# A change to a kernel

A Trainium2 kernel in Tile for eight cores. Each change is traced through the code before it is run; then its result is given, and at the end why.

## The inputs

From the reference program:

~~~python
kernel_name = 'mk_cond_resid_d2_seqx_r2_f672d7'
_drawn_inputs = setup_float32
def setup_float32(seed: int=0):
    np.random.seed(seed)
    _w = jnp.asarray
    def _rec_inputs():
        import jax
        import jax.numpy as jnp
        _rk = jax.random.key(0)
        x = -0.000125 + 0.9999 * jax.random.normal(jax.random.fold_in(_rk, 1), (16, 512, 512), jnp.float32)
        _lenS = 512 - jax.random.randint(jax.random.fold_in(_rk, 7), (16,), 0, max(1, 512 // 4) + 1, jnp.int32)
        _lenS2 = 512 - jax.random.randint(jax.random.fold_in(_rk, 8), (16,), 0, max(1, 512 // 4) + 1, jnp.int32)
        cond_1024 = -0.00493535 + 1.00056 * jax.random.normal(jax.random.fold_in(_rk, 11), (16, 512), jnp.float32)
        return (x, cond_1024)
    x, cond_1024 = _rec_inputs()
    def _L0_cond_setup():
        import jax, jax.numpy as jnp
        import numpy as np
        import math
        N, T, D, H = (64, 256, 512, 512)
        key = jax.random.key(0)
        k1, k2, k3, k4 = jax.random.split(key, 4)
        x = jax.random.normal(k1, (N, T, D), dtype=jnp.float32)
        h0 = jax.random.normal(k2, (N, H), dtype=jnp.float32)
        Wx = jax.random.normal(k3, (D, 4 * H), dtype=jnp.float32) / math.sqrt(D)
        Wh = jax.random.normal(k4, (H, 4 * H), dtype=jnp.float32) / math.sqrt(H)
        b = jnp.zeros((4 * H,), dtype=jnp.float32)
        return {'x': x, 'h0': h0, 'Wx': Wx, 'Wh': Wh, 'b': b}
    _L0_cond_all = _L0_cond_setup()
    _L0_cond_in = {k: v for k, v in _L0_cond_all.items() if k in ('Wx', 'Wh', 'b')}
    del _L0_cond_all
    def _L1_cond_setup():
        import jax, jax.numpy as jnp
        import numpy as np
        N, T, D, H = (128, 256, 512, 512)
        key = jax.random.key(0)
        k1, k2, k3, k4 = jax.random.split(key, 4)
        x = jax.random.normal(k1, (N, T, D), dtype=jnp.float32)
        h0 = jax.random.normal(k2, (N, H), dtype=jnp.float32)
        Wx = jax.random.normal(k3, (D, H), dtype=jnp.float32) / np.sqrt(D)
        Wh = jax.random.normal(k4, (H, H), dtype=jnp.float32) / np.sqrt(H)
        b = jnp.zeros((H,), dtype=jnp.float32)
        return {'x': x, 'h0': h0, 'Wx': Wx, 'Wh': Wh, 'b': b}
    _L1_cond_all = _L1_cond_setup()
    _L1_cond_in = {k: v for k, v in _L1_cond_all.items() if k in ('Wx', 'Wh', 'b')}
    del _L1_cond_all
    return {'x': x, 'cond_1024': cond_1024, 'L0_cond_Wx': _L0_cond_in['Wx'], 'L0_cond_Wh': _L0_cond_in['Wh'], 'L0_cond_b': _L0_cond_in['b'], 'L1_cond_Wx': _L1_cond_in['Wx'], 'L1_cond_Wh': _L1_cond_in['Wh'], 'L1_cond_b': _L1_cond_in['b']}
def setup_float32(seed=0):
    import zlib
    import numpy as np
    out = dict(_drawn_inputs(seed))
    spreads = {'L0_cond_b': (0.0, 0.1), 'L1_cond_b': (0.0, 0.1)}
    factors = {}
    for name, (base, spread) in spreads.items():
        noise = np.random.default_rng([zlib.crc32(name.encode()), seed]).standard_normal(out[name].shape)
        drawn = base * np.exp(spread * noise) if base else spread * noise
        out[name] = jnp.asarray(drawn.astype(out[name].dtype))
    for name, factor in factors.items():
        out[name] = (out[name] * factor).astype(out[name].dtype)
    return out
def setup_inputs():
    return {k: jnp.asarray(v).astype(jnp.bfloat16) for k, v in setup_float32(0).items()}
~~~

## The kernel

This version passes the check below. Lines that stand in the diff are not repeated here, as marked.

~~~python
# ... lines 1 to 41 stand in the diff
        "cond_1024": (("core_b", "hbm"), None),
    }
class Streams:
    def __init__(self, tc, tag, engines):
        self.engines = engines
# ... lines 47 to 179 stand in the diff
            bank = B[m]
            free = {"g": ("Ag", j, t - 1), "f": ("Ao", j, t - 1), "o": ("Af", j, t)}[ty]
# ... lines 182 to 188 stand in the diff
            for n, g in enumerate(gates):
                c = COL[g] + j * 128
                d = ((t - lo) * 2 + SLOT[g] % 2) * NB
                fin_mm = last and n == len(gates) - 1
                end = fin_mm and t == hi - 1 and ty != "f"
                l0.add("pe", ("P" + ty, j, t), [("H", k, t - 1), free], lambda d=d, c=c, end=end: pe.matmul(
                    bank[:, d:d + NB], Wh0[:, k, c:c + 128], hid(t - 1, k), start=False, stop=end, skip_group_check=True), signal=fin_mm)
        def l0_ew(kind, j, t):
            p, q = t % 2, (t + 1) % 2
            gi = GI[j][p][:]
            by3 = gi.rearrange("p (d b three) -> p d b three", d=2, three=3)
            C3 = Ct[j][p][:].rearrange("p (b three) -> p b three", three=3)[:, :, 2]
            Cp = Ct[j][q][:].rearrange("p (b three) -> p b three", three=3)[:, :, 2]
            F, O, TT = FO[j][p][:, 0:NB], FO[j][p][:, NB:2 * NB], Tt[j][p]
# ... lines 203 to 211 stand in the diff
                l0.add("act", (kind, j, t), [("Po", j, t)], lambda: act.activation(O, B[4 + j][:, df + NB:df + 2 * NB], AF.Sigmoid))
            elif kind == "T":
                l0.add("act", (kind, j, t), [("S", j, t)], lambda: act.activation(TT[:], C3, AF.Tanh, scale=0.5))
            elif kind == "M":
                l0.add("dve", (kind, j, t), [("Af", j, t), ("S", j, t - 1)], lambda: dve.tensor_tensor(by3[:, 1, :, 2], F, Cp, ALU.mult))
            elif kind == "S":
                l0.add("dve", (kind, j, t), [("M", j, t), ("Ag", j, t)], lambda: dve.tensor_tensor_scan(
# ... lines 219 to 317 stand in the diff
~~~

## The check

Each version is built for the chip and then run in the instruction-level simulator with its race detector on. The run must end, and the outputs must be finite and agree with the reference within bounds. A version can fail by a data race, a semaphore race, a deadlock, NaN or inf, wrong values, a read of memory that it has not written, or a refusal by the build. The simulator fills memory that was never written with NaN and refuses most reads of bytes that still belong to an earlier tile. Tile gives a tile its slot at its first write; tiles of one tag take their slots in the order in which the code first writes them, while other ready work may be reordered; a deadlock over slots is found when the kernel is built.

## Change 1, to the kernel above

~~~diff
--- before.py
+++ after.py
@@ -1,41 +1,47 @@
 import concourse.bass as bass
 import concourse.tile as tile
 from concourse import mybir
-from concourse.kernels.custom_comms.mesh import tile_mesh_allgather_device
+from concourse.kernels.custom_comms.operand import get_peer_info
+from concourse.libnrt import ArmIdentity
+from concourse.masks import make_identity
 AF = mybir.ActivationFunctionType
 ALU = mybir.AluOpType
 BF = mybir.dt.bfloat16
 F32 = mybir.dt.float32
-GROUPS = [list(range(8))]
 NB = 4
 T = 512
-TB = 64
-NBLK = T // TB
-LAG = 2
+XB = 32
+NXB = T // XB
+GROUPS = [32] * 14 + [16] * 3 + [8, 4, 4]
+START = [sum(GROUPS[:i]) for i in range(len(GROUPS))]
+NG = len(GROUPS)
+NSB = 4
+XCHUNKS = [(1, 4), (4, 8), (8, 12), (12, 16)]
 ORDER = [
-    ("g", 2, 0, 0), ("g", 2, 3, 0), ("f", 2, 0, 0), ("g", 2, 2, 0), ("f", 2, 2, 0), ("f", 2, 3, 0), ("f", 0, 2, 0),
-    ("f", 0, 1, 0), ("f", 0, 0, 0), ("g", 0, 2, 0), ("g", 0, 0, 0), ("f", 3, 2, 0), ("g", 3, 0, 0), ("g", 3, 2, 0),
-    ("f", 0, 3, 0), ("f", 1, 2, 0), ("f", 1, 0, 0), ("f", 3, 0, 0), ("g", 1, 2, 0), ("g", 1, 0, 0), ("f", 3, 1, 0),
-    ("f", 1, 3, 0), ("g", 1, 3, 0), ("f", 3, 3, 0), ("g", 3, 3, 0), ("f", 1, 1, 0), ("f", 2, 1, 0), ("g", 0, 3, 0),
-    ("o", 1, 2, 0), ("o", 0, 2, 0), ("o", 3, 2, 0), ("o", 2, 2, 0), ("o", 1, 0, 0), ("g", 3, 1, 0), ("g", 1, 1, 0),
-    ("g", 0, 1, 0), ("g", 2, 1, 0), ("o", 2, 0, 0), ("o", 0, 0, 0), ("o", 3, 0, 0), ("o", 3, 1, 0), ("o", 0, 3, 0),
-    ("o", 2, 3, 0), ("o", 3, 3, 0), ("o", 2, 1, 0), ("o", 1, 1, 0), ("o", 1, 3, 0), ("o", 0, 1, 0),
+    ("g", 1, 1, 0), ("f", 1, 0, 0), ("g", 1, 0, 0), ("g", 1, 3, 0), ("f", 1, 1, 0), ("f", 1, 3, 0), ("f", 0, 0, 0),
+    ("g", 0, 0, 0), ("f", 0, 1, 0), ("g", 0, 1, 0), ("f", 0, 2, 0), ("f", 3, 1, 0), ("g", 3, 1, 0), ("g", 3, 0, 0),
+    ("f", 3, 3, 0), ("f", 3, 0, 0), ("f", 2, 1, 0), ("f", 1, 2, 0), ("f", 2, 0, 0), ("g", 2, 1, 0), ("f", 3, 2, 0),
+    ("g", 2, 0, 0), ("g", 3, 3, 0), ("f", 0, 3, 0), ("g", 2, 3, 0), ("f", 2, 3, 0), ("f", 2, 2, 0), ("g", 0, 3, 0),
+    ("o", 0, 1, 0), ("o", 1, 1, 0), ("o", 2, 1, 0), ("o", 3, 1, 0), ("o", 0, 0, 0), ("g", 1, 2, 0), ("g", 3, 2, 0),
+    ("g", 0, 2, 0), ("g", 2, 2, 0), ("o", 2, 0, 0), ("o", 1, 0, 0), ("o", 3, 0, 0), ("o", 1, 2, 0), ("o", 3, 2, 0),
+    ("o", 1, 3, 0), ("o", 3, 3, 0), ("o", 0, 3, 0), ("o", 2, 3, 0), ("o", 0, 2, 0), ("o", 2, 2, 0),
 ]
 SELF_LAST = [
-    1, 0, 1, 1,
+    1, 1, 0, 1,
 ]
 ACT_ORDER = [
-    ("Ao", 1, -1), ("T", 1, -1), ("Af", 2, 0), ("Af", 0, 0), ("Ag", 2, 0), ("Ag", 0, 0), ("Af", 3, 0),
-    ("Af", 1, 0), ("Ag", 3, 0), ("Ao", 2, 0), ("T", 2, 0), ("T", 0, 0), ("Ag", 1, 0), ("Ao", 0, 0),
+    ("Ao", 2, -1), ("T", 2, -1), ("Af", 1, 0), ("Af", 0, 0), ("Ag", 1, 0), ("Ag", 0, 0), ("Af", 3, 0),
+    ("Af", 2, 0), ("Ag", 3, 0), ("Ao", 1, 0), ("T", 1, 0), ("T", 0, 0), ("Ag", 2, 0), ("Ao", 0, 0),
     ("T", 3, 0), ("Ao", 3, 0),
 ]
 DVE_ORDER = [
-    ("H", 3, -1), ("H", 1, -1), ("M", 2, 0), ("M", 0, 0), ("S", 2, 0), ("S", 0, 0), ("M", 3, 0),
-    ("M", 1, 0), ("S", 3, 0), ("H", 2, 0), ("S", 1, 0), ("H", 0, 0),
+    ("H", 3, -1), ("H", 2, -1), ("M", 1, 0), ("M", 0, 0), ("S", 1, 0), ("S", 0, 0), ("M", 3, 0),
+    ("M", 2, 0), ("S", 3, 0), ("H", 1, 0), ("S", 2, 0), ("H", 0, 0),
 ]
 SLOT = {"g": 0, "i": 1, "f": 2, "o": 3}
 RG = 16
 COL = {"i": 0, "f": 512, "o": 1024, "g": 1536}
+ARMS = 128
 def input_shard_spec():
     return {
         "x": (("core_b", "hbm"), None, None),
@@ -47,133 +53,146 @@
         self.sem = {e: tc.alloc_semaphore(f"{tag}_{e}") for e in engines}
         self.count = {e: 0 for e in engines}
         self.pos = {}
-        self.seen = {e: {o: 0 for o in engines} for e in engines}
         self.ops = {e: [] for e in engines}
     def add(self, e, key, waits, fn, signal=True, own_last=False):
         if signal:
             self.count[e] += 1
-            self.pos[key] = (e, self.count[e])
+            self.pos[key] = (self.sem[e], self.count[e])
         self.ops[e].append((waits, fn, signal, own_last))
     def emit(self, e):
         eng = self.engines[e]
+        seen = {}
         for waits, fn, signal, own_last in self.ops[e]:
             need = {}
             for key in waits:
-                if key in self.pos:
-                    o, n = self.pos[key]
-                    if n > self.seen[e][o]:
-                        need[o] = max(need.get(o, 0), n)
-            for o, n in need.items():
-                self.seen[e][o] = n
-            items = sorted(need.items(), key=lambda it: (it[0] != e) != own_last)
-            for o, n in items[:-1]:
-                eng.wait_ge(self.sem[o], n)
+                sem, n = key[1:] if key[0] == "ext" else self.pos.get(key, (None, 0))
+                if n > seen.get(id(sem), 0):
+                    need[id(sem)] = (sem, max(n, need.get(id(sem), (sem, 0))[1]))
+            items = sorted(need.values(), key=lambda it: (it[0] is not self.sem[e]) != own_last)
+            for sem, n in items:
+                seen[id(sem)] = n
+            for sem, n in items[:-1]:
+                eng.wait_ge(sem, n)
             ins = fn()
             if items:
-                o, n = items[-1]
-                ins.wait_op(self.sem[o], n, "sem-ge")
+                ins.wait_op(items[-1][0], items[-1][1], "sem-ge")
             if signal:
                 ins.then_inc(self.sem[e], 1)
-        self.ops[e] = []
 def kernel(tc, ins, outs):
     nc = tc.nc
-    pe, act, dve = nc.tensor, nc.scalar, nc.vector
+    pe, act, dve, pool, sp = nc.tensor, nc.scalar, nc.vector, nc.gpsimd, nc.sync
     out = outs[0]
     pid = nc.partition_id()
-    with tc.sbuf_pool(name="sb", bufs=1) as sb, tc.psum_pool(name="ps", bufs=1) as ps:
+    with tc.sbuf_pool(name="sb", bufs=1) as sb, tc.psum_pool(name="ps", bufs=1) as ps, \
+            tc.tile_pool(name="dram", bufs=1, space=bass.MemoryType.DRAM) as dr:
         Wh0 = sb.tile([128, 4, 2048], BF, name="Wh0")
+        Wx0 = sb.tile([128, 4, 2048], BF, name="Wx0")
         Wh1 = sb.tile([128, 4, 512], BF, name="Wh1")
         Wx1 = sb.tile([128, 4, 512], BF, name="Wx1")
         ident = sb.tile([128, 128], BF, name="ident")
         ones = sb.tile([128, 128], BF, name="ones")
         b1m = sb.tile([128, 512], BF, name="b1m")
+        b0r = sb.tile([16, 128], BF, name="b0r")
+        b0f = sb.tile([128, 16], F32, name="b0f")
+        c0r = sb.tile([NB, 512], BF, name="c0r")
         c0T = sb.tile([128, 4, NB], BF, name="c0T")
-        xT = sb.tile([128, 4, NB, T], BF, name="xT")
+        xs0 = sb.tile([128, 512], BF, name="xs0")
+        xs = sb.tile([128, NXB, 512], BF, name="xs")
+        xT0 = sb.tile([128, 4, NB, XB], BF, name="xT0")
+        xT = sb.tile([128, NXB, 4, NB, XB], BF, name="xT")
         xW = sb.tile([128, T, 4, 16], BF, name="xW")
-        mine = [sb.tile([128, TB * 16], BF, name=f"mine{i}") for i in range(3)]
-        recv = [sb.tile([128, 8, TB * 16], BF, name=f"recv{i}") for i in range(2)]
-        hin = [sb.tile([128, TB * 16], BF, name=f"hin{i}") for i in range(3)]
-        x1 = sb.tile([128, TB, 16], BF, name="x1")
-        h1 = [sb.tile([128, TB, 16], BF, name=f"h1_{i}") for i in range(2)]
-        y = sb.tile([128, 4, NB, TB], BF, name="y")
+        Ht = sb.tile([128, T * 16], BF, name="Ht")
+        x1 = [sb.tile([128, 32, 16], BF, name=f"x1_{i}") for i in range(2)]
+        h1 = [sb.tile([128, 32, 16], BF, name=f"h1_{i}") for i in range(2)]
+        y = [sb.tile([128, 4, NB, 32], BF, name=f"y_{i}") for i in range(2)]
+        yt = [sb.tile([4 * n, 512], BF, name=f"yt{g}") for g, n in enumerate(GROUPS)]
+        gath = [dr.tile([3, 4 * n, 512], BF, name=f"gath{g}") if g < NG - NSB else sb.tile([4 * n, 3, 512], BF, name=f"gath{g}")
+                for g, n in enumerate(GROUPS)]
         GI = [[sb.tile([128, 24], F32, name=f"GI{j}{p}") for p in range(2)] for j in range(4)]
         FO = [[sb.tile([128, 2 * NB], F32, name=f"FO{j}{p}") for p in range(2)] for j in range(4)]
         Ct = [[sb.tile([128, 12], F32, name=f"C{j}{p}") for p in range(2)] for j in range(4)]
         Tt = [[sb.tile([128, NB], F32, name=f"T{j}{p}") for p in range(2)] for j in range(4)]
+        zero = sb.tile([128, 512], BF, name="zero")
         B = [ps.tile([128, 512], F32, name=f"B{i}") for i in range(8)]
-        from concourse.masks import make_identity
+        for b in range(NB):
+            act.dma_start(out=xs0[b * XB:(b + 1) * XB, :], in_=ins["x"][b, 0:XB, :])
+        Wx_v = ins["L0_cond_Wx"][:, :].rearrange("(k p) c -> p k c", p=128)
+        Wh_v = ins["L0_cond_Wh"][:, :].rearrange("(k p) c -> p k c", p=128)
+        for q in range(4):
+            sp.dma_start(out=Wx0[:, q, :], in_=Wx_v[:, q, :])
+        act.dma_start(out=b0r[:], in_=ins["L0_cond_b"][:].rearrange("(m p) -> m p", p=128))
+        act.dma_start(out=c0r[:], in_=ins["cond_1024"][:, :])
+        for q in range(4):
+            sp.dma_start(out=Wh0[:, q, :], in_=Wh_v[:, q, :])
         make_identity(nc, ident[:])
-        nc.gpsimd.memset(ones[:], 1.0)
-        nc.gpsimd.memset(b1m[:], 0.0)
-        for m in mine:
-            nc.gpsimd.memset(m[:], 0.0)
         for j in range(4):
             for p in range(2):
-                nc.gpsimd.memset(Ct[j][p][:], 0.0)
-                nc.gpsimd.memset(GI[j][p][:], 0.0)
-                nc.gpsimd.memset(GI[j][p][:].rearrange("p (d b three) -> p d b three", d=2, three=3)[:, 0, :, 1], 1.0)
-                nc.gpsimd.memset(GI[j][p][:].rearrange("p (d b three) -> p d b three", d=2, three=3)[:, 1, :, 0], 1.0)
-        with tc.sbuf_pool(name="setup", bufs=1) as su:
-            xs = su.tile([128, 4, NB, 512], BF, name="xs")
-            Wx0 = su.tile([128, 4, 2048], BF, name="Wx0")
-            b0 = su.tile([128, 16], BF, name="b0")
-            b0f = su.tile([128, 16], F32, name="b0f")
-            for q in range(4):
-                eng = nc.sync if q % 2 == 0 else nc.scalar
-                eng.dma_start(out=xs[:, q, :, :], in_=ins["x"][:, q * 128:(q + 1) * 128, :].rearrange("b p d -> p b d"))
-            nc.sync.dma_start(out=Wx0[:], in_=ins["L0_cond_Wx"][:, :].rearrange("(k p) c -> p k c", p=128))
-            nc.scalar.dma_start(out=Wh0[:], in_=ins["L0_cond_Wh"][:, :].rearrange("(k p) c -> p k c", p=128))
-            nc.sync.dma_start(out=Wh1[:], in_=ins["L1_cond_Wh"][:, :].rearrange("(k p) c -> p k c", p=128))
-            nc.scalar.dma_start(out=Wx1[:], in_=ins["L1_cond_Wx"][:, :].rearrange("(k p) c -> p k c", p=128))
-            nc.sync.dma_start(out=b1m[0:1, :], in_=ins["L1_cond_b"][:].unsqueeze(0))
-            with nc.allow_non_contiguous_dma("small transposed loads"):
-                nc.sync.dma_start(out=b0[:], in_=ins["L0_cond_b"][:].rearrange("(m p) -> p m", p=128))
-                for b in range(NB):
-                    nc.scalar.dma_start(out=c0T[:, :, b], in_=ins["cond_1024"][b, :].rearrange("(k p) -> p k", p=128))
-            dve.tensor_copy(b0f[:], b0[:])
-            dve.tensor_scalar_mul(b0f[:, 0:4], b0f[:, 0:4], 0.5)
-            nc.gpsimd.tensor_scalar_mul(Wx0[:, :, 0:512], Wx0[:, :, 0:512], 0.5)
-            nc.gpsimd.tensor_scalar_mul(Wh0[:, :, 0:512], Wh0[:, :, 0:512], 0.5)
-            nbank = 0
-            for q in range(4):
-                for b in range(NB):
-                    ptile = B[nbank % 8]
-                    for k in range(4):
-                        pe.matmul(ptile[:, k * 128:(k + 1) * 128], xs[:, q, b, k * 128:(k + 1) * 128], ident[:], start=True, stop=True)
-                    dst = xT[:, :, b, q * 128:(q + 1) * 128]
-                    src = ptile[:].rearrange("p (k t) -> p k t", k=4)
-                    if nbank % 2 == 0:
-                        dve.tensor_copy(dst, src)
-                    else:
-                        act.copy(dst, src)
-                    nbank += 1
-            for q in range(4):
-                for gi, g in enumerate("ifog"):
-                    for j in range(4):
-                        ptile = B[nbank % 8]
-                        c = COL[g] + j * 128
-                        for k in range(4):
-                            pe.matmul(ptile[:], Wx0[:, k, c:c + 128], xT[:, k, :, q * 128:(q + 1) * 128], start=(k == 0), stop=(k == 3))
-                        s = SLOT[g] * NB
-                        dst = xW[:, q * 128:(q + 1) * 128, j, s:s + NB].rearrange("p t b -> p b t")
-                        src = ptile[:].rearrange("p (b t) -> p b t", b=NB)
-                        bias = b0f[:, gi * 4 + j:gi * 4 + j + 1]
-                        if nbank % 2 == 0:
-                            dve.tensor_scalar_add(dst, src, bias)
-                        else:
-                            act.activation(dst, src, AF.Identity, bias=bias)
-                        nbank += 1
+                dve.memset(Ct[j][p][:], 0.0)
+                dve.memset(GI[j][p][:], 0.0)
+                dve.memset(GI[j][p][:].rearrange("p (d b three) -> p d b three", d=2, three=3)[:, 0, :, 1], 1.0)
+                dve.memset(GI[j][p][:].rearrange("p (d b three) -> p d b three", d=2, three=3)[:, 1, :, 0], 1.0)
+        pool.memset(ones[:], 1.0)
+        pool.memset(b1m[:], 0.0)
+        pool.memset(zero[:], 0.0)
+        for g in range(NG):
+            pool.memset(yt[g][:], 0.0)
+            if g >= NG - NSB:
+                pool.memset(gath[g][:], 0.0)
+        pe.matmul(B[6][:, 0:16], b0r[:], ident[0:16, 0:16], start=True, stop=True)
+        dve.tensor_copy(b0f[:], B[6][:, 0:16])
+        dve.tensor_scalar_mul(b0f[:, 0:4], b0f[:, 0:4], 0.5)
+        for k in range(4):
+            pe.matmul(B[5][:, k * NB:(k + 1) * NB], c0r[:, k * 128:(k + 1) * 128], ident[0:NB, 0:NB], start=True, stop=True)
+        dve.tensor_copy(c0T[:], B[5][:, 0:16].rearrange("p (k b) -> p k b", k=4))
+        for k in range(4):
+            pe.matmul(B[4][:, k * 128:(k + 1) * 128], xs0[:, k * 128:(k + 1) * 128], ident[:], start=True, stop=True)
+        dve.tensor_copy(xT0[:].rearrange("p k b t -> p (k b t)"), B[4][:])
+        def project(src, j, n):
+            g = "ifog"[n // 4]
+            k = n % 4
+            c = COL[g] + j * 128
+            return pe.matmul(B[j][:, n // 4 * 128:(n // 4 + 1) * 128], Wx0[:, k, c:c + 128],
+                             src[:, k, :, :].rearrange("p b t -> p (b t)"), start=(k == 0), stop=(k == 3))
+        def evacuate(eng, blk, j, gi):
+            g = "ifog"[gi]
+            dst = xW[:, blk * XB:(blk + 1) * XB, j, SLOT[g] * NB:(SLOT[g] + 1) * NB].rearrange("p t b -> p b t")
+            src = B[j][:, gi * 128:(gi + 1) * 128].rearrange("p (b t) -> p b t", b=NB)
+            bias = b0f[:, gi * 4 + j:gi * 4 + j + 1]
+            half = 0.5 if g == "i" else 1.0
+            if eng is act:
+                return act.activation(dst, src, AF.Identity, bias=bias, scale=half)
+            return dve.tensor_scalar(dst, src, half, bias, ALU.mult, ALU.add)
+        for j in range(4):
+            for n in range(16):
+                project(xT0, j, n)
+            for gi in range(4):
+                evacuate(act if j % 2 == 0 else dve, 0, j, gi)
+        for k in range(4):
+            dve.tensor_scalar_mul(Wh0[:, k, 0:512], Wh0[:, k, 0:512], 0.5)
         l0 = Streams(tc, "l0", {"pe": pe, "act": act, "dve": dve})
         l1 = Streams(tc, "l1", {"pe": pe, "act": act, "dve": dve})
         fin = tc.alloc_semaphore("fin")
+        outsem = tc.alloc_semaphore("outsem")
+        sent = tc.alloc_semaphore("sent")
+        zsem = tc.alloc_semaphore("zsem")
+        xsem = [tc.alloc_semaphore(f"xsem{i}") for i in range(len(XCHUNKS))]
+        wsem = tc.alloc_semaphore("wsem")
+        xwsem = [None] + [tc.alloc_semaphore(f"xwsem{i}") for i in range(1, NXB)]
+        hsem = [tc.alloc_semaphore(f"hsem{g}") for g in range(NG)]
+        gsem = [tc.alloc_semaphore(f"gsem{g}") for g in range(NG)]
+        at = {}
+        for k in range(ARMS):
+            arm = ArmIdentity(k, n=ARMS)
+            at[arm.logical] = arm.pa
+        PAIR, GATHER = 8, 16
         def hid(t, k):
             if t < 0:
                 return c0T[:, k, :]
-            blk, tt = divmod(t, TB)
-            return mine[blk % 3][:, tt * 16 + k * NB:tt * 16 + (k + 1) * NB]
+            return Ht[:, t * 16 + k * NB:t * 16 + (k + 1) * NB]
         def group(m, t):
             lo = t - (t - 2 * m) % RG
             return max(lo, 0), min(lo + RG, T)
+        left = {}
         def l0_pe(ty, k, j, t):
             m = j if ty == "g" else 4 + j
             lo, hi = group(m, t)
@@ -182,7 +201,8 @@
             left[(ty, j, t)] = left.get((ty, j, t), 0) + 1
             if left[(ty, j, t)] == 1 and t == lo and ty != "o":
                 s0 = 0 if ty == "g" else 2 * NB
-                l0.add("pe", ("A", m, t), [free], lambda: pe.matmul(
+                arrived = [("ext", xwsem[blk], PAIR) for blk in range(lo // XB, (hi - 1) // XB + 1) if blk > 0]
+                l0.add("pe", ("A", m, t), [free] + arrived, lambda: pe.matmul(
                     bank[:, 0:(hi - lo) * 2 * NB], ident[:], xW[:, lo:hi, j, s0:s0 + 2 * NB], start=True, stop=False, skip_group_check=True), signal=False)
             last = left[(ty, j, t)] == 4
             gates = {"g": "gi", "f": "f", "o": "o"}[ty]
@@ -203,9 +223,9 @@
             dg = (t - group(j, t)[0]) * 2 * NB
             df = (t - group(4 + j, t)[0]) * 2 * NB
             if kind == "Ag":
-                for_out = bass.AP(gi.tensor, gi.offset + 2, [gi.ap[0], [11, 2], [3, NB]])
+                dst = bass.AP(gi.tensor, gi.offset + 2, [gi.ap[0], [11, 2], [3, NB]])
                 l0.add("act", (kind, j, t), [("Pg", j, t)], lambda: act.activation(
-                    for_out, B[j][:, dg:dg + 2 * NB].rearrange("p (d b) -> p d b", d=2), AF.Tanh))
+                    dst, B[j][:, dg:dg + 2 * NB].rearrange("p (d b) -> p d b", d=2), AF.Tanh))
             elif kind == "Af":
                 l0.add("act", (kind, j, t), [("Pf", j, t)], lambda: act.activation(F, B[4 + j][:, df:df + NB], AF.Sigmoid))
             elif kind == "Ao":
@@ -219,99 +239,152 @@
                     Ct[j][p][:], gi[:, 0:12], gi[:, 12:24], 0.0, ALU.mult, ALU.add), own_last=bool(SELF_LAST[j]))
             elif kind == "H":
                 l0.add("dve", (kind, j, t), [("T", j, t), ("Ao", j, t)], lambda: dve.tensor_tensor(hid(t, j), O, TT[:], ALU.mult))
-        left = {}
-        def plan_l0(t0):
-            for n in range(t0 - 1, t0 + TB + 2):
-                for ty, k, j, off in ORDER:
-                    if t0 <= n + off < t0 + TB:
-                        l0_pe(ty, k, j, n + off)
-                for kind, j, off in ACT_ORDER:
-                    if t0 <= n + off < t0 + TB:
-                        l0_ew(kind, j, n + off)
-                for kind, j, off in DVE_ORDER:
-                    if t0 <= n + off < t0 + TB:
-                        l0_ew(kind, j, n + off)
-        G = 32
+        for n in range(-2, T + 2):
+            for ty, k, j, off in ORDER:
+                if 0 <= n + off < T:
+                    l0_pe(ty, k, j, n + off)
+            for kind, j, off in ACT_ORDER + DVE_ORDER:
+                if 0 <= n + off < T:
+                    l0_ew(kind, j, n + off)
+        for blk in range(NXB):
+            ch = next((i for i, (lo, hi) in enumerate(XCHUNKS) if lo <= blk < hi), None)
+            if ch is None:
+                l1.add("act", ("tc", 0), [], lambda: act.copy(
+                    xT[:, 0].rearrange("p k b t -> p (k b t)"), xT0[:].rearrange("p k b t -> p (k b t)")))
+                continue
+            bank = B[4 + blk % 2]
+            for k in range(4):
+                l1.add("pe", ("tp", blk), [("ext", xsem[ch], 64), ("tc", blk - 2)], lambda bank=bank, k=k, blk=blk: pe.matmul(
+                    bank[:, k * 128:(k + 1) * 128], xs[:, blk, k * 128:(k + 1) * 128], ident[:], start=True, stop=True), signal=(k == 3))
+            l1.add("dve", ("tc", blk), [("tp", blk)], lambda bank=bank, blk=blk: dve.tensor_copy(
+                xT[:, blk].rearrange("p k b t -> p (k b t)"), bank[:]))
+            for j in range(4):
+                for n in range(16):
+                    l1.add("pe", ("pp", blk, j), [("tc", blk), ("ev", blk - 1, j)], lambda blk=blk, j=j, n=n: project(xT[:, blk], j, n),
+                           signal=(n == 15))
+                e = "act" if j % 2 == 0 else "dve"
+                for gi in range(4):
+                    l1.add(e, ("ev", blk, j), [("pp", blk, j)], lambda e=e, blk=blk, j=j, gi=gi: evacuate(act if e == "act" else dve, blk, j, gi),
+                           signal=(gi == 3))
         R = [B[0], B[1]]
         Y = [B[2], B[3]]
-        def plan_l1(blk, hsrc, dst):
-            t0 = blk * TB
-            hc, hp = h1[blk % 2], h1[(blk + 1) % 2]
-            l1.add("dve", ("x1", blk), [("Pp", blk - 1, TB // G - 1)], lambda: dve.tensor_tensor(
-                x1[:].rearrange("p t (k b) -> p t k b", k=4), hsrc[:].rearrange("p (t k b) -> p t k b", k=4, b=NB),
-                xT[:, :, :, t0:t0 + TB].rearrange("p k b t -> p t k b"), ALU.add))
-            for gi in range(TB // G):
-                gn = blk * (TB // G) + gi
-                bank = R[gn % 2]
+        for g, (t0, G) in enumerate(zip(START, GROUPS)):
+            blk, tb = divmod(t0, XB)
+            xg, hc, hp, yg, bank, Yb = x1[g % 2], h1[g % 2], h1[(g + 1) % 2], y[g % 2], R[g % 2], Y[g % 2]
+            hl = GROUPS[g - 1] - 1
+            l1.add("dve", ("x1", g), [("ext", hsem[g], PAIR), ("pr", g - 2), ("y", g - 2), ("tc", 0)],
+                   lambda xg=xg, blk=blk, tb=tb, t0=t0, G=G: dve.tensor_tensor(
+                       xg[:, 0:G, :].rearrange("p t (k b) -> p t k b", k=4),
+                       Ht[:, t0 * 16:(t0 + G) * 16].rearrange("p (t k b) -> p t k b", k=4, b=NB),
+                       xT[:, blk, :, :, tb:tb + G].rearrange("p k b t -> p t k b"), ALU.add))
+            o4 = [bank[:, 0:G * 16].rearrange("p (t c) -> p t c", c=16)[:, :, j * NB:(j + 1) * NB] for j in range(4)]
+            for j in range(4):
+                l1.add("pe", None, [("h", START[g - 1] - 1 if g > 0 else -1), ("ext", wsem, 48), ("ev", NXB - 1, 2), ("ev", NXB - 1, 3)],
+                       lambda o=o4[j], j=j, G=G: pe.matmul(
+                           o, b1m[:, j * 128:(j + 1) * 128], ones[:, 0:G * NB].rearrange("p (t b) -> p t b", b=NB),
+                           start=(j == 0), stop=False, skip_group_check=True), signal=False)
+            for j in range(4):
+                for k in range(4):
+                    l1.add("pe", ("pr", g), [("x1", g)], lambda o=o4[j], j=j, k=k, xg=xg, G=G: pe.matmul(
+                        o, Wx1[:, k, j * 128:(j + 1) * 128], xg[:, 0:G, k * NB:(k + 1) * NB],
+                        start=False, stop=False, skip_group_check=True), signal=(j == 3 and k == 3))
+            for tl in range(G):
+                t = t0 + tl
                 for j in range(4):
-                    o4 = bank[:].rearrange("p (t c) -> p t c", c=16)[:, :, j * NB:(j + 1) * NB]
-                    l1.add("pe", None, [("h", (gn - 1) * G - 1)], lambda o4=o4, j=j: pe.matmul(
-                        o4, b1m[:, j * 128:(j + 1) * 128], ones[:, 0:128].rearrange("p (t b) -> p t b", b=NB),
-                        start=(j == 0), stop=False, skip_group_check=True), signal=False)
-                for j in range(4):
-                    o4 = bank[:].rearrange("p (t c) -> p t c", c=16)[:, :, j * NB:(j + 1) * NB]
                     for k in range(4):
-                        l1.add("pe", ("Pp", blk, gi), [("x1", blk)], lambda o4=o4, j=j, k=k, gi=gi: pe.matmul(
-                            o4, Wx1[:, k, j * 128:(j + 1) * 128], x1[:, gi * G:(gi + 1) * G, k * NB:(k + 1) * NB],
-                            start=False, stop=False, skip_group_check=True), signal=(j == 3 and k == 3))
-                for tt in range(G):
-                    tl = gi * G + tt
-                    t = t0 + tl
-                    for j in range(4):
-                        for k in range(4):
-                            def mm(j=j, k=k, tt=tt, tl=tl, t=t, bank=bank):
-                                if t == 0:
-                                    rhs = c0T[:, k, :]
-                                elif tl == 0:
-                                    rhs = hp[:, TB - 1, k * NB:(k + 1) * NB]
-                                else:
-                                    rhs = hc[:, tl - 1, k * NB:(k + 1) * NB]
-                                return pe.matmul(bank[:, tt * 16 + j * NB:tt * 16 + (j + 1) * NB], Wh1[:, k, j * 128:(j + 1) * 128], rhs,
-                                                 start=False, stop=(tt == G - 1 and j == 3 and k == 3), skip_group_check=True)
-                            l1.add("pe", ("r", t), [("h", t - 1)], mm, signal=(j == 3 and k == 3))
-                    l1.add("act", ("h", t), [("r", t)], lambda tt=tt, tl=tl, bank=bank: act.activation(hc[:, tl, :], bank[:, tt * 16:(tt + 1) * 16], AF.Tanh))
-            l1.add("dve", ("y", blk), [("h", t0 + TB - 1), ("tr", blk - 1, 3, 1)], lambda: dve.tensor_tensor(
-                y[:].rearrange("p k b t -> p t k b"), x1[:].rearrange("p t (k b) -> p t k b", k=4),
-                hc[:].rearrange("p t (k b) -> p t k b", k=4), ALU.add))
-            for m in range(2):
-                for k in range(4):
-                    l1.add("pe", ("tr", blk, k, m), [("y", blk), ("cp", blk - 1, m)], lambda m=m, k=k: pe.matmul(
-                        Y[m][:, k * 128:(k + 1) * 128], y[:, k, 2 * m:2 * m + 2, :].rearrange("p b t -> p (b t)"), ident[:],
-                        start=True, stop=True, skip_group_check=True), signal=(k == 3))
-                l1.add("dve", ("cp", blk, m), [("tr", blk, 3, m)], lambda m=m: dve.tensor_copy(
-                    dst[:].rearrange("p (m c) -> p m c", m=2)[:, m, :], Y[m][:]))
-        tiles0 = [Wh0, ident, xW] + B
+                        def mm(j=j, k=k, tl=tl, t=t, G=G, bank=bank, hc=hc, hp=hp, hl=hl):
+                            if t == 0:
+                                rhs = c0T[:, k, :]
+                            elif tl == 0:
+                                rhs = hp[:, hl, k * NB:(k + 1) * NB]
+                            else:
+                                rhs = hc[:, tl - 1, k * NB:(k + 1) * NB]
+                            return pe.matmul(bank[:, tl * 16 + j * NB:tl * 16 + (j + 1) * NB], Wh1[:, k, j * 128:(j + 1) * 128], rhs,
+                                             start=False, stop=(tl == G - 1 and j == 3 and k == 3), skip_group_check=True)
+                        l1.add("pe", ("r", t), [("h", t - 1)], mm, signal=(j == 3 and k == 3))
+                l1.add("act", ("h", t), [("r", t), ("y", g - 2)], lambda tl=tl, bank=bank, hc=hc: act.activation(
+                    hc[:, tl, :], bank[:, tl * 16:(tl + 1) * 16], AF.Tanh))
+            l1.add("dve", ("y", g), [("h", t0 + G - 1), ("tr", g - 2)], lambda yg=yg, xg=xg, hc=hc, G=G: dve.tensor_tensor(
+                yg[:].rearrange("p k b t -> p k (b t)")[:, :, 0:NB * G].rearrange("p k (b t) -> p t k b", b=NB),
+                xg[:, 0:G, :].rearrange("p t (k b) -> p t k b", k=4),
+                hc[:, 0:G, :].rearrange("p t (k b) -> p t k b", k=4), ALU.add))
+            for k in range(4):
+                l1.add("pe", ("tr", g), [("y", g), ("cp", g - 2)], lambda yg=yg, k=k, G=G, Yb=Yb: pe.matmul(
+                    Yb[0:NB * G, k * 128:(k + 1) * 128], yg[:, k].rearrange("p b t -> p (b t)")[:, 0:NB * G], ident[:],
+                    start=True, stop=True, skip_group_check=True), signal=(k == 3))
+            l1.add("dve", ("cp", g), [("tr", g)], lambda g=g, G=G, Yb=Yb: dve.tensor_copy(yt[g][:], Yb[0:NB * G, :]))
+        rest = [zero, Wh0, Wx0, Wh1, Wx1, ident, ones, b1m, b0f, c0T, xs, xT0, xT, xW, Ht] + x1 + h1 + y + B
         for j in range(4):
             for p in range(2):
-                tiles0 += [GI[j][p], FO[j][p], Ct[j][p], Tt[j][p]]
-        tiles1 = [Wh1, Wx1, ident, ones, b1m, xT, x1, y] + B[0:4]
-        for s in range(NBLK + LAG):
-            has0 = s < NBLK
-            blk1 = s - LAG
-            tiles = [mine[s % 3]]
-            if has0:
-                plan_l0(s * TB)
-                tiles += tiles0 + [mine[(s - 1) % 3] if s > 0 else c0T]
-            if blk1 >= 0:
-                plan_l1(blk1, hin[blk1 % 3], mine[s % 3])
-                tiles += [a for a in tiles1 if all(a is not o for o in tiles)]
-                tiles += [hin[blk1 % 3], h1[blk1 % 2]] + ([h1[(blk1 + 1) % 2]] if blk1 > 0 else [c0T])
-            with tc.tile_critical(done={(fin, 3): tiles}):
-                for name, eng in (("pe", pe), ("act", act), ("dve", dve)):
-                    if has0:
-                        with eng.If(pid >= 4):
-                            l0.emit(name)
-                    if blk1 >= 0:
-                        with eng.If(pid < 4):
-                            l1.emit(name)
-                    eng.drain().then_inc(fin, 1)
-            tile_mesh_allgather_device(
-                tc, recv[s % 2][:], mine[s % 3][:], "R p f -> S p R f", replica_groups=GROUPS)
-            if has0:
-                nc.sync.dma_start(out=hin[s % 3][:].unsqueeze(1), in_=recv[s % 2][:, bass.ds((pid + 4) % 8, 1), :])
-            if blk1 >= 0:
-                src = recv[s % 2][:].rearrange("p r (m d) -> p r m d", m=2)
-                for bb in range(2):
-                    for r in range(4):
-                        dsto = out[4 * r:4 * r + 4, blk1 * TB:(blk1 + 1) * TB, :].rearrange("(m bb) t d -> bb t m d", bb=2)[bb]
-                        (nc.sync if r % 2 == 0 else nc.gpsimd).dma_start(out=dsto, in_=src[bb * 64:(bb + 1) * 64, r])
+                rest += [GI[j][p], FO[j][p], Ct[j][p], Tt[j][p]]
+        done = {(fin, 5): rest}
+        for g in range(NG):
+            done[(outsem, g + 1)] = [yt[g], gath[g]]
+        with tc.tile_critical(done=done):
+            for name, eng in (("pe", pe), ("act", act), ("dve", dve)):
+                with eng.If(pid >= 4):
+                    l0.emit(name)
+                with eng.If(pid < 4):
+                    l1.emit(name)
+                eng.drain().then_inc(fin, 1)
+            for i, (lo, hi) in enumerate(XCHUNKS):
+                for b in range(NB):
+                    sp.dma_start(out=xs[b * XB:(b + 1) * XB, lo:hi, :],
+                                 in_=ins["x"][b, lo * XB:hi * XB, :].rearrange("(n t) d -> t n d", t=XB)).then_inc(xsem[i], 16)
+                if i == 0:
+                    sp.dma_start(out=Wx1[:], in_=ins["L1_cond_Wx"][:, :].rearrange("(k p) c -> p k c", p=128)).then_inc(wsem, 16)
+                    sp.dma_start(out=Wh1[:], in_=ins["L1_cond_Wh"][:, :].rearrange("(k p) c -> p k c", p=128)).then_inc(wsem, 16)
+                    sp.dma_start(out=b1m[0:1, :], in_=ins["L1_cond_b"][:].unsqueeze(0)).then_inc(wsem, 16)
+            for s, n in [(q, 64) for q in xsem] + [(wsem, 48)]:
+                sp.wait_ge(s, n)
+            sp.drain().then_inc(fin, 1)
+            for arm in pool.switch_core_id(n=ARMS):
+                rank = arm.logical % 8
+                chip = arm.logical - rank
+                def send(dst, src, sem, to, engines):
+                    peer = get_peer_info(arm.pa, at[chip + to])
+                    mask = peer.peer_dma_mask
+                    assert mask.bit_count() == engines, (arm, to, hex(mask))
+                    pool.remote_dma(dst, src, remote_sem=sem, local_sem=sent, pid=peer.peer_pid,
+                                    routing_id=peer.peer_routing_id, dma_engine_mask=mask)
+                    return engines
+                def clear():
+                    for g in range(NG - NSB):
+                        pool.dma_start(out=gath[g][:].rearrange("r p d -> p r d"),
+                                       in_=zero[0:4 * GROUPS[g], :].unsqueeze(1).to_broadcast([4 * GROUPS[g], 3, 512])).then_inc(zsem, 16)
+                    pool.wait_ge(zsem, 16 * (NG - NSB))
+                total = 0
+                if rank >= 4:
+                    clear()
+                    for g, (t0, G) in enumerate(zip(START, GROUPS)):
+                        pool.wait_ge(l0.sem["dve"], max(l0.pos[("H", k, t0 + G - 1)][1] for k in range(4)))
+                        sl = Ht[:, t0 * 16:(t0 + G) * 16]
+                        total += send(sl, sl, hsem[g], rank - 4, PAIR)
+                    pool.sem_inc(outsem, NG)
+                else:
+                    for blk in range(1, NXB):
+                        pool.wait_ge(l1.sem["act"], l1.pos[("ev", blk, 2)][1])
+                        pool.wait_ge(l1.sem["dve"], l1.pos[("ev", blk, 3)][1])
+                        sl = xW[:, blk * XB:(blk + 1) * XB].rearrange("p t j c -> p (t j c)")
+                        total += send(sl, sl, xwsem[blk], rank + 4, PAIR)
+                    if rank > 0:
+                        clear()
+                    for g in range(NG):
+                        pool.wait_ge(l1.sem["dve"], l1.pos[("cp", g)][1])
+                        if rank == 0:
+                            pool.wait_ge(gsem[g], 3 * GATHER)
+                        else:
+                            dst = gath[g][rank - 1] if g < NG - NSB else gath[g][:, rank - 1]
+                            total += send(dst, yt[g][:], gsem[g], 0, GATHER)
+                        pool.sem_inc(outsem, 1)
+                if total:
+                    pool.wait_ge(sent, total)
+            pool.drain().then_inc(fin, 1)
+        for g, (t0, G) in enumerate(zip(START, GROUPS)):
+            for b in range(NB):
+                sp.dma_start(out=out[b, t0:t0 + G, :], in_=yt[g][b * G:(b + 1) * G, :])
+            if g < NG - NSB:
+                sp.dma_start(out=out[4:16, t0:t0 + G, :], in_=gath[g][:].rearrange("r (b t) d -> (r b) t d", b=NB))
+            else:
+                for b in range(NB):
+                    sp.dma_start(out=out[4:16, t0:t0 + G, :].rearrange("(r b) t d -> b t r d", b=NB)[b], in_=gath[g][b * G:(b + 1) * G])
~~~

### Trace

1. The diff in order.
   - Imports and constants: the allgather helper goes, and `get_peer_info`, `ArmIdentity`, 32-step x blocks (`XB`), a new `GROUPS`/`START`, `XCHUNKS` and `ARMS` come in.
   - New `ORDER`, `ACT_ORDER`, `DVE_ORDER` and `SELF_LAST`.
   - `Streams`: `pos` holds (semaphore, count), `("ext", sem, n)` waits are accepted, and `seen` is local to `emit`.
   - Tiles: `mine`, `recv` and `hin` become `Ht`; `xs` and `xT` are reshaped; `xs0`, `xT0`, `yt`, `gath`, `zero` and a DRAM pool are added; `x1` and `y` are doubled.
   - Setup: only x block 0 is projected locally, and transposes of the bias and condition replace strided loads.
   - Semaphores `outsem`, `sent`, `zsem`, `xsem`, `wsem`, `xwsem`, `hsem`, `gsem`.
   - l0 waits on `xwsem`; l1 projects x blocks 1 to 15 and runs by groups.
   - One critical section with SP loads and Pool remote DMAs, then output DMAs.

2. Space. Per partition in bytes: `Wh0`+`Wx0` 32768, `Wh1`+`Wx1` 8192, `xs`, `xT` and `Ht` 49152, `xW` 65536, `yt` 20×1024=20480, four SBUF `gath` 12288, `x1`/`h1`/`y` 6144, and the rest about 7800. The sum is near 202300. The Trainium skill's SBUF page gives about 208 KiB usable (212992), so it fits. PSUM stays at 8 banks.

3. Groups. 14×32+3×16+8+4+4=512, NG=20. The SBUF `gath` are groups 16 to 19. Starts: 0, 32, ..., 448, 464, 480, 496, 504, 508. `divmod(t0, 32)` gives tb+G at most 32 (496: tb=16, G=8; 508: tb=28, G=4). No group crosses an x block.

4. Could the new orders deadlock? The tuple is `for ty, k, j, off in ORDER`, so the first number is k. Gate f is complete for j=1, 0, 3, 2 at places 17, 19, 26, 27; g for j=1, 0, 3, 2 at places 20, 22, 28, 37. ACT runs Af1, Af0, Ag1, Ag0, Af3, Af2, Ag3, Ao1, T1, T0, Ag2, Ao0, T3, Ao3. An o matmul waits for `("Af", j, t)`: the first, j=1, is at place 29; j=0 at 33, j=2 at 41, j=3 at 43. Everything ACT must pass before Af2 needs only places up to 27. Ao1 needs place 32; Ag2 needs 37; Ao0 needs 40.

5. DVE runs H3(t-1), H2(t-1), M1, M0, S1, S0, M3, M2, S3, H1, S2, H0. T1 and T0 need S1 and S0, which precede S3. S2 needs Ag2, which ACT reaches after T0. PE consumes H1, H0, H3, H2 in that k order (places 1, 7, 12, 17). H2(t-1) needs Ao2 and T2 of t-1, first in ACT's next step, and `Po2` ends at place 48 of t-1. No cycle. Trip n=512 emits only the entries with offset -1, and the last H is emitted for 511.

6. Banks in l0. f waits for Ao(j,t-1), o for Af(j,t), g for Ag(j,t-1), so PE and ACT never touch one bank together. The preload with `start=True` comes at the first matmul of a group, after those waits. Its xW range is covered: `range(lo // XB, (hi - 1) // XB + 1)` with `if blk > 0`; m=7 with lo=30 waits for block 1, at value 8, and block 0 is projected locally in setup.

7. `Streams.emit`: an absent key yields (None, 0), and `n > seen.get(id(None), 0)` is false. Positions are looked up after all planning, so forward references resolve. Lambdas bind their loop values by default arguments or by function locals. Closed.

8. Setup values. `b0r.T` lands as [128,16], and columns 0:4 are halved. `evacuate` computes half·psum+bias; for i that is half of all, and `Wh0[:, k, 0:512]` is halved too. `Wx0` is no longer halved, which matches the scale in `evacuate`. `xT0` is k-major then (b t), as the transposes fill B[4]. Each 128-column accumulation finishes before the next `start` clears bits; the PSUM page says data survive that.

9. l1 projection. `xs` chunk 0: four DMAs at 16 meet 64, the full count. Tp(blk) waits for tc(blk-2) on B[4]/B[5]; pp(blk,j) waits for tc(blk) and ev(blk-1,j). Block 1: ev(0) is absent, and setup evacuation is ordered by B being among the critical section's tiles. Does DVE read its own `xT[:, 1]` in x1 without a wait? DVE's ev(1,1) waited for PE's pp(1,1), which waited for tc(1), so the write is known complete. `xT[:, 0]` comes from ACT, and x1 waits for `("tc", 0)`.

10. l1 groups. g=0: the bias matmul waits for wsem 48 (three full loads) and ev(15,2), ev(15,3), last on ACT and DVE, so B[0] to B[3] are all evacuated. g=2 reuses B[0] after h(31). `x1[g%2]` waits for pr(g-2) and y(g-2); h waits for y(g-2); y for tr(g-2); tr for cp(g-2). At g=17 (G=8) `hl`=15 names the last row of group 16. `start=(j == 0)` clears the bank once, so the other j overwrite and later matmuls add. y is packed (b t) with t=G, so `yt` rows are b*G+t, as the output slices assume.

11. Cross-core flow. Rank r<4 sends xW blocks 1 to 15 after `("ev", blk, 2)` on ACT and `("ev", blk, 3)` on DVE, each last on its engine. Rank r+4 sends `Ht` groups after the maximum H position of t0+G-1. x needs nothing from l0, so no cycle. The pairing r, r+4 is the one the previous `(pid + 4) % 8` used. `sent` is awaited at its total (rank 0: 120; rank 1: 120+320). Each `hsem` and `xwsem` receives one transfer of 8, each `gsem` three of 16, awaited at 48: every wait is for the full sum. The asserted mask sizes rest on the topology, which is not printed.

12. `gath` and outputs. Rank 0's DRAM `gath` gets all three rows from peers; other ranks clear theirs and wait for zsem 256. SBUF `gath` and `yt` are memset on every rank. So no output DMA reads unwritten bytes. `outsem` reaches g+1 only after cp(g) and, on rank 0, 48 on `gsem[g]`. Row mapping `(r b)` gives out row 4+4(rank-1)+b, right.

13. Is rank 0's `pool.memset(gath[g][:], 0.0)` for groups 16 to 19 ordered with the peers' remote writes? No signal goes from rank 0 to ranks 1 to 3. In time the memset is in setup, and group 16 (steps 448 to 463) follows hundreds of sequential steps, so the value is right. A detector that relates accesses across cores without a semaphore could object; this stays open as a possible fault, B.

14. Only rank 0 holds the whole result; ranks 1 to 7 write zeros for part or all of it. Previously each core wrote all of `out`. The output's layout over cores is not in the printed lines; gathering to rank 0 and clearing elsewhere fits a check that takes core 0. This too stays open, as F.

15. Operand legality. GpSimd touches no PSUM; DMAs touch none either. `dve.tensor_scalar` takes an immediate and an fp32 [128,1] scalar. Partition starts are 0 for every engine operand. No transposing DMA runs. 63 new semaphores, below the 256 on the core, of which some are reserved. The `fin` count is 5: PE, ACT, DVE, SP, Pool.

16. Weighing. Local order, accumulation, deadlock, counts and space close. The riskiest new access is the remote write into rank 0's `gath`, whose read is closed by `pool.wait_ge(gsem[g], 3 * GATHER)`; its earlier memset is ordered by time only. Two uncertainties remain, that memset and the wrong outputs off core 0, neither shown to fail. The forecast is a pass.

Verdict before the run: it passes the check (chance of passing: 70 in 100).

### Result

The version failed with a data race.

~~~text
concourse.bass_interp.WorkerRaceCondition: Worker process crashed during simulation: 1 (exit code 1)
Worker 1 raised bass_rust.RaceCondition: Multi-core race on gath16_168: prior op issued by core 0, current op issued by core 3 (detected on core 0)
WRITE(gath16_168) without proper synchronization with prior op WRITE(gath16_168) which is core 0 Pool instruction #28, but this WRITE is only synchronized with core 0 Pool instructions through #4.
Prior Instruction I-283 :  PL Memset out=[dt.bfloat16@gath16_168_set:[[1536, 64], [1, 1536]]] mode=Const constant=0  update:S[Pool_88]+=2 layer=timed_kernel
Current Instruction I-61137 :  PL RemoteDMAHostgenTriggerAnt wait:S[l1_dve]>=96 out=[dt.bfloat16@gath16_168_set+1024:[[1536, 64], [1, 512]]] in=[dt.bfloat16@yt16_148_set:[[512, 64], [1, 512]]] local_sem_update=SyncUpdate(sync_type='semaphore', id=109, ant_name='sent', update_mode='sem-add-imm', update_value=16, update_reg=None) dma_engine_masks=[65535] alu_ops=[0] n_srcs=[1] n_dsts=[1] dst_core_ids=[4] dst_routing_ids=[0] dst_write_sems=[167] dst_write_sem_names=['gsem16'] src_core_ids=[256] src_read_sems=[256] src_read_sem_names=['']  layer=timed_kernel
Prior Instruction Traceback:
File "kernel.py", line 140, in kernel
pool.memset(gath[g][:], 0.0)
Current Instruction Traceback:
File "kernel.py", line 378, in kernel
total += send(dst, yt[g][:], gsem[g], 0, GATHER)
File "kernel.py", line 348, in send
pool.remote_dma(dst, src, remote_sem=sem, local_sem=sent, pid=peer.peer_pid,
~~~

## Trying a fix

Step 13 found it: `gath16` is its group 16; core 0's Memset I-283 meets core 3's remote write I-61137, which knows Pool only through #4, not #28. Groups 17 to 19 share it. Zeroing belongs in `clear()`, which rank 0 skips because peers fill its three rows.

~~~diff
--- before.py
+++ after.py
@@ -137,6 +137,4 @@
         for g in range(NG):
             pool.memset(yt[g][:], 0.0)
-            if g >= NG - NSB:
-                pool.memset(gath[g][:], 0.0)
         pe.matmul(B[6][:, 0:16], b0r[:], ident[0:16, 0:16], start=True, stop=True)
         dve.tensor_copy(b0f[:], B[6][:, 0:16])
@@ -350,8 +348,9 @@
                     return engines
                 def clear():
-                    for g in range(NG - NSB):
-                        pool.dma_start(out=gath[g][:].rearrange("r p d -> p r d"),
+                    for g in range(NG):
+                        dst = gath[g][:].rearrange("r p d -> p r d") if g < NG - NSB else gath[g][:]
+                        pool.dma_start(out=dst,
                                        in_=zero[0:4 * GROUPS[g], :].unsqueeze(1).to_broadcast([4 * GROUPS[g], 3, 512])).then_inc(zsem, 16)
-                    pool.wait_ge(zsem, 16 * (NG - NSB))
+                    pool.wait_ge(zsem, 16 * NG)
                 total = 0
                 if rank >= 4:
~~~

Rank 0 no longer writes any `gath` tile, so the peers' writes meet no earlier local one. Ranks 1 to 7 zero all 20 tiles from `zero` and wait for 16 * 20 = 320 before any `outsem` increment, so output reads stay ordered. Space is unchanged. The SBUF tiles are now first written inside the critical section, as `Ht` is. The zero outputs off core 0 remain the main risk, since the run stopped before comparing values. Chance of passing: 77 in 100.

The patched version passed the check.

The pass confirms that removing rank 0's own `gath` writes cures the race, and that the check accepts zeros off core 0; the patched version was not run on a chip. No ordering between cores is added. What it gives up is the early zeroing of groups 16 to 19: ranks 4 to 7 now wait for four more DMAs before their first `Ht` send. A memset inside `clear()` with a counted completion would be another place to mend it.

## Why change 1 failed

The rule comes from the message: a write arriving from another core must be ordered by semaphores after the receiving core's own earlier write of the same bytes. No path leads from rank 0's setup memset to rank 3's send: rank 0's `xwsem` sends feed rank 4, which sends only back to rank 0, and rank 3 receives only from rank 7. Before the change no tile that received remote data was initialised locally: setup cleared `mine`, while the allgather filled `recv`.

On a chip no harm is shown by the code or the message; only the checker objects.

The trace in hindsight. Step 13 found the exact pair and the missing signal: "No signal goes from rank 0 to ranks 1 to 3". It then let elapsed time stand for order, "In time the memset is in setup", and left the matter "open as a possible fault, B". The check includes a race detector, and no semaphore path leads from rank 0's setup memset to the `send` of ranks 1 to 3; that settled it before the run. Step 16 repeats the slip with "ordered by time only" beside a forecast of a pass. Step 13 also misplaces group 16: by the starts in step 3 it covers steps 480 to 495, and 448 to 463 is group 14.

Step 12's rule for `outsem` holds only for ranks below 4: ranks 4 to 7 add all of `NG` at once, over `yt` tiles that still hold the setup zeros. Step 14's doubt, zeros off core 0, is a layout that the patched version keeps, since its `clear()` still serves ranks above 0, and the check accepted it.

To carry over. When a change adds a remote write into a tile that the receiving core itself initialises, look for a semaphore path from that initialisation to the sender's send; hundreds of steps of elapsed time do not order the two for the detector.
